# A change to a kernel

A Trainium2 kernel in raw Bass. Each change is traced through the code before it is run; then its result is given, and at the end why.

## The inputs

From the reference program:

~~~python
kernel_name = 'mk_macaron_d4_jaxref_r8_9ecdd6'
~~~

The reference program's inputs, by name, type and shape:

~~~text
L0_attn_x: float32 [4, 512, 128]
L0_attn_wq: float32 [128, 128]
L0_attn_bq: float32 [128]
L0_attn_wu: float32 [128, 128]
L0_attn_bu: float32 [128]
L0_ffn_router_w: float32 [128, 8]
L0_ffn_w0_kernel: float32 [8, 128, 688]
L0_ffn_w1_kernel: float32 [8, 128, 688]
L0_ffn_wo_kernel: float32 [8, 688, 128]
L1_attn_attention_mask: int32 [4, 512]
L1_attn_Wk: float32 [128, 128]
L1_attn_bk: float32 [128]
L1_attn_Wka: float32 [128, 128]
L1_attn_bka: float32 [128]
L1_attn_Wv: float32 [128, 128]
L1_attn_bv: float32 [128]
L1_attn_gamma: float32 [128]
L1_attn_beta: float32 [128]
L1_ffn_w1_w: float32 [512, 128]
L1_ffn_w1_s: float32 [512]
L1_ffn_w2_w: float32 [512, 128]
L1_ffn_w2_s: float32 [512]
L1_ffn_h1_w: float32 [512, 512]
L1_ffn_h1_s: float32 [512]
L1_ffn_h2_w: float32 [512, 512]
L1_ffn_h2_s: float32 [512]
L1_ffn_w3_w: float32 [128, 512]
L1_ffn_w3_s: float32 [128]
L2_attn_Wq: float32 [128, 128]
L2_attn_bq: float32 [128]
L2_attn_Wk: float32 [128, 128]
L2_attn_bk: float32 [128]
L2_attn_Wv: float32 [128, 128]
L2_attn_bv: float32 [128]
L2_attn_Wo: float32 [128, 128]
L2_attn_bo: float32 [128]
L2_ffn_Wr: float32 [128, 8]
L2_ffn_br: float32 [8]
L2_ffn_W_up: float32 [4, 128, 341]
L2_ffn_b_up: float32 [4, 341]
L2_ffn_W_down: float32 [8, 341, 128]
L2_ffn_b_down: float32 [8, 128]
L3_attn_w_q: float32 [128, 128]
L3_attn_w_k: float32 [128, 128]
L3_attn_w_v: float32 [128, 128]
L3_attn_w_o: float32 [128, 128]
L3_ffn_Wr: float32 [128, 8]
L3_ffn_br: float32 [8]
L3_ffn_W1: float32 [8, 128, 512]
L3_ffn_b1: float32 [8, 512]
L3_ffn_W2: float32 [8, 512, 256]
L3_ffn_b2: float32 [8, 256]
L3_ffn_W3: float32 [8, 256, 128]
L3_ffn_b3: float32 [8, 128]
~~~

## The kernel

This version passes the check below. Parts that the changes do not touch are left out, as marked.

~~~python
from contextlib import ExitStack
import numpy as np
import concourse.bass as bass
from concourse import mybir
ALU = mybir.AluOpType
ACT = mybir.ActivationFunctionType
F32 = mybir.dt.float32
BF16 = mybir.dt.bfloat16
F32R = mybir.dt.float32r
I32 = mybir.dt.int32
U32 = mybir.dt.uint32
X = mybir.AxisListType.X
EPS = 1e-5
NT = 16
CHUNKS = 4
# ... lines 16 to 20 left out
class Signal:
    def __init__(self, sem):
        self.sem, self.n, self.value, self.counted = sem, 0, {}, False
    def tick(self, *key):
        self.n += 1
        self.value[key] = self.n
        return self.sem, 1
# ... lines 28 to 31 left out
    def at(self, *key):
        return self.sem, self.value[key] if self.counted else 1
    def now(self):
        return self.sem, self.n
class Queue:
    def __init__(self, e, counting=False):
        self.e, self.passed, self.counting = e, {}, counting
    def wait_ge(self, sem, value):
        if value and self.passed.get(sem.name, 0) < value:
            self.passed[sem.name] = value
            self.e.wait_ge(sem, value)
class Counting:
    def __getattr__(self, name):
        return lambda *a, **k: self
class Stage:
    def __init__(self, pe, act, dve, pool, sp, banks=None, free=None):
# ... lines 48 to 59 stand in the diff
    e.matmul(o, l[0], r[0], start=start, stop=False)
    e.matmul(o, l[0], r[1], start=False, stop=False)
    return e.matmul(o, l[1], r[0], start=False, stop=stop)
def build(nc, ins, out):
    ctx = ExitStack()
    with ctx:
        signals = []
        def signal(name):
            signals.append(Signal(ctx.enter_context(nc.semaphore(name))))
            return signals[-1]
        sb = lambda n, s, d=F32: ctx.enter_context(nc.sbuf_tensor(n, s, d))
        wide = [ctx.enter_context(nc.psum_tensor(f"bank{i}", [128, 1024], F32))[:, :] for i in range(4)]
        bank = [wide[i // 2][:, i % 2 * 512:i % 2 * 512 + 512] for i in range(8)]
# ... lines 73 to 80 left out
        st = sb("st", [128, NT, 6])
# ... lines 82 to 85 left out
        def take(name, n, dt=F32):
            size = -(-n * (2 if dt == BF16 else 4) // 64) * 64
            a = nc.sbuf_base
            for lo, hi in sorted(mem["used"]):
                if a < hi and a + size > lo:
                    a = hi
            assert a + size <= nc.sbuf_top, (name, n, a + size, nc.sbuf_top)
            mem["n"] += 1
            mem["used"].append((a, a + size))
            return nc.alloc_sbuf_tensor_at(f"{name}{mem['n']}", [128, n], dt, offset=a)[:, :]
# ... lines 96 to 103 left out
        def cF(name):
            a, b = CF_AT[name]
            return cf[:, a:b]
# ... lines 107 to 109 left out
        ident, iota = cF("ident"), cF("iota")
        identb, tri, onesb = cB("ident"), cB("tri"), cB("ones")
# ... lines 112 to 117 left out
        pre_in = [signal("pre_in0"), signal("pre_in1")]
        step, steppool = signal("dve_step"), signal("pool_step")
        stage_end = signal("stage_end")
        xsum, var, rstd, xn_vector, xn_scalar = (signal(n) for n in ("xsum", "var", "rstd", "xn_vector", "xn_scalar"))
        feat, xt_set, route_mm, logits = (signal(n) for n in ("feat", "xt_set", "route_mm", "logits"))
        exp_set = signal("exp_set")
        w_hi, w_set, w_lo, x_hi, x_set, x_lo = (signal(n) for n in ("w_hi", "w_set", "w_lo", "x_hi", "x_set", "x_lo"))
        mask_set, rank, slot_set, one_hot, dispatched = (signal(n) for n in ("mask_set", "rank", "slot_set", "one_hot", "dispatched"))
        up_done, gelu_set, down_done, y_done = (signal(n) for n in ("up_done", "gelu_set", "down_done", "y_done"))
        def transpose(e, o, i):
            p = i.shape[0]
            return e.transpose(o, i, ident[0:p, 0:p] if i.dtype == F32 else identb[0:p, 0:p])
        def tile_key(m, t):
            return (m, t // 4) if t % 4 == 3 else (m, t // 4, t % 4)
        def scalar_norm(m):
            return m in (1, 5, 7, 9, 10)
        def xn_set(m):
            return xn_scalar if scalar_norm(m) else xn_vector
        def stats_dve(q, m, c):
            e = q.e
            for t in range(4 * c, 4 * c + 4):
                a = e.bn_stats(st[:, t, :], x[:, t, :])
            a.then_inc(*step.tick())
            q.wait_ge(*step.now())
            for t in range(4 * c, 4 * c + 4):
                a = e.bn_aggr(mv[:, t, :], st[:, t, :])
            a.then_inc(*var.tick(m, c))
        def stats_pool(q, m, c):
            e, k = q.e, slice(4 * c, 4 * c + 4)
            def chain(a):
                a.then_inc(*steppool.tick())
                q.wait_ge(*steppool.now())
            def root(r, v):
                chain(e.tensor_scalar(r, v, EPS, None, ALU.add))
                return e.tensor_tensor(r, r, cF("mhalf")[:, k], ALU.pow)
            q.wait_ge(*const_in.at())
            q.wait_ge(*var.at(m, c))
            if m == 4:
                chain(root(rs[:, k], mv[:, k, 1]))
                chain(e.tensor_tensor(sq[:, k], mv[:, k, 1], rs[:, k], ALU.mult))
                chain(e.tensor_tensor(sq[:, k], sq[:, k], rs[:, k], ALU.mult))
                chain(root(sq[:, k], sq[:, k]))
                e.tensor_tensor(rs[:, k], rs[:, k], sq[:, k], ALU.mult).then_inc(*rstd.tick(m, c))
            elif scalar_norm(m):
                e.tensor_scalar(nb[:, k], mv[:, k, 0], -1.0, None, ALU.mult)
                chain(root(rs[:, k], mv[:, k, 1]))
                e.tensor_tensor(nb[:, k], nb[:, k], rs[:, k], ALU.mult).then_inc(*rstd.tick(m, c))
            else:
                root(rs[:, k], mv[:, k, 1]).then_inc(*rstd.tick(m, c))
        def norm_dve(q, m, c):
            if not scalar_norm(m):
                q.wait_ge(*rstd.at(m, c))
                for t in range(4 * c, 4 * c + 4):
                    a = q.e.tensor_scalar(XN[m % 2][:, t, 0:128], x[:, t, :], mv[:, t, 0:1], rs[:, t:t + 1], ALU.subtract, ALU.mult)
                a.then_inc(*xn_vector.tick(m, c))
        def norm_act(q, m, c):
            if scalar_norm(m):
                q.wait_ge(*rstd.at(m, c))
                for t in range(4 * c, 4 * c + 4):
                    a = q.e.activation(XN[m % 2][:, t, 0:128], x[:, t, :], ACT.Identity, bias=nb[:, t:t + 1], scale=rs[:, t:t + 1])
# ... lines 178 to 186 left out
        def features_act(q, m, c, stage):
            q.wait_ge(*feat.at(m, c))
            q.e.copy(XT[m % 2][:, c * 512:(c + 1) * 512], bank[stage.banks[c]]).then_inc(*xt_set.tick(m, c))
        def finish_pe(q, m, c, stage, pre):
            if m < LAST:
                if c == 3:
                    pre.pe(q)
                if m != 4 and c >= 2:
                    features_pe(q, m, c - 2, stage)
        def finish_act(q, m, c, stage, pre):
            if m < LAST:
                if c > 0:
                    norm_act(q, m, c - 1)
                if c == 3 and m != 4:
                    pre.act(q)
                if m != 4 and c >= 2:
                    features_act(q, m, c - 2, stage)
                    pre.halve_act(q, c - 2)
        def finish_dve(q, m, c, pre, ready=None):
            if m < LAST:
                if c == 3:
                    pre.dve(q)
                if c > 0:
                    norm_dve(q, m, c - 1)
                q.wait_ge(*(ready or xsum.at(m, c)))
                stats_dve(q, m, c)
        def finish_pool(q, m, c, pre):
            if m < LAST:
                stats_pool(q, m, c)
                if c == 3:
                    pre.pool(q)
                if c >= 2:
                    pre.halve_pool(q, c - 2)
        def finish_sp(q, m, c):
            if m == LAST:
                q.wait_ge(*xsum.at(m, c))
                q.e.dma_start(o_dram[:, 4 * c:4 * c + 4, :], x[:, 4 * c:4 * c + 4, :]).then_inc(*out_done.land())
        def begin_pe(q, m, stage, pre):
# ... lines 225 to 227 left out
            if pre.route is not None:
                stage.free(q, "logits")
                q.wait_ge(*pre_in[m % 2].at(m if pre.loaded is None else pre.loaded))
            for c in range(CHUNKS):
                if c >= 2:
                    features_pe(q, m, c, stage)
                if pre.route is not None:
                    q.wait_ge(*xt_set.at(m, c))
                    for t in range(4 * c, 4 * c + 4):
                        a = e.matmul(bank[stage.banks["logits"]][:, t * 8:t * 8 + 8], XT[m % 2][:, t * 128:(t + 1) * 128],
                                     pre.route, start=True, stop=True)
            if pre.route is not None:
                a.then_inc(*route_mm.tick(m))
        def begin_act(q, m, stage, pre):
            norm_act(q, m, 3)
            if m == 4:
                pre.act(q)
                return
            for c in (2, 3):
                features_act(q, m, c, stage)
            pre.halve_act(q, 2)
            if pre.route is not None:
# ... lines 250 to 257 stand in the diff
        def barrier(q, m, between=None):
            q.e.drain().then_inc(*stage_end.tick(m))
            if between is not None:
                between(q)
            q.wait_ge(stage_end.sem, 5 * (m + 1))
        def router_dve(q, n, lg, raw, tmp, mx):
            e = q.e
# ... lines 265 to 270 left out
            e.reciprocal(mx, mx).then_inc(*step.tick())
            q.wait_ge(*step.now())
            e.tensor_tensor(raw, tmp, bc8(mx), ALU.mult).then_inc(*step.tick())
            q.wait_ge(*step.now())
        def router_act(q, n, tmp):
            q.wait_ge(*step.at("shifted", n))
            q.e.activation(tmp, tmp, ACT.Exp, bias=0.0, scale=1.0).then_inc(*exp_set.tick(n))
        def argmax_dve(q, v, m, mx, tmp, vm):
# ... lines 279 to 283 left out
            e.tensor_tensor(tmp, tmp, te3(cF("ridx")), ALU.mult).then_inc(*step.tick())
# ... lines 285 to 295 left out
        def pre_l0(m):
# ... lines 297 to 302 left out
            def halve_act(q, c):
                q.wait_ge(*xn_set(m).at(m, c))
                q.e.copy(part(hi, c), part(xn, c)).then_inc(*x_hi.tick(m, c))
            def halve_pool(q, c):
                q.wait_ge(*x_hi.at(m, c))
                q.e.tensor_tensor(part(lo, c), part(xn, c), part(hi, c).bitcast(F32), ALU.subtract).then_inc(*x_lo.tick(m, c))
            return Pre(sp, (hi, lo), route=rw, halve_act=halve_act, halve_pool=halve_pool)
        def l0_ffn(n, pre, prepare):
            m = n + 1
            RING = 10
            xs = pre.buf
            first = len(mem["used"])
            w_in = [[twin("w", size) for size in (FH + 64, 640)] for _ in range(3)]
            wh = [[take("wh", size, F32R) for size in (FH + 64, 640)] for _ in range(2)]
            w_out = [twin("wo", 768) for _ in range(2)]
            woh = [take("woh", 768, F32R) for _ in range(2)]
            qr = [take("q", 512) for _ in range(4)]
# ... lines 320 to 327 left out
            d = [take("d", 512, F32R) for _ in range(8)]
            d += [z[:, i * 512:(i + 1) * 512] for z in (XTr[n % 2], XNr[n % 2]) for i in range(4)]
            both = take("xd", 8 * 1024, F32R)
            eoT = [take("eoT", 1024) for _ in range(2)]
# ... lines 332 to 349 left out
            def pe(q):
# ... lines 351 to 466 left out
                for c in range(CHUNKS):
                    if c >= 2:
                        q.wait_ge(*xsum.at(m, c - 2))
                        combine(c, 0, 4).then_inc(*y_done.tick(n, c))
                    finish_pe(q, m, c, stage, nxt)
            def act(q):
                e = q.e
                q.wait_ge(*step.at("shifted", n))
                e.activation(ex, diff, ACT.Exp, bias=0.0, scale=1.0).then_inc(*exp_set.tick(n))
                def split_in(i, k):
# ... lines 477 to 479 left out
                    e.copy(wh[i % 2][k], w_in[i % 3][k][0]).then_inc(*w_hi.tick(n, i, k))
                def split_out(i):
# ... lines 482 to 485 left out
                    e.copy(woh[i % 2][0:48, 640:], w_out[i % 2][0][0:48, 640:]).then_inc(*w_hi.tick(n, i, "out"))
# ... lines 487 to 506 left out
                def place(use):
                    if use[0] == "turn":
                        t = use[1]
                        q.wait_ge(*turned.at(n, t))
                        e.copy(d[t], bank[7]).then_inc(*ct_set.tick(n, t))
                    elif use[0] == "gates":
                        for h in range(2):
                            q.wait_ge(*rank.at(n, "gates", h))
                            e.copy(eoq[h], bank[6 + h]).then_inc(*ct_set.tick(n, "gates", h))
                    elif use[0] == "eo":
                        k, r = use[1:]
                        q.wait_ge(*gates_set.at(n, k, r))
                        e.copy(eo[:, k, 4 * r:4 * r + 4, 0, :], eoq[r].rearrange("p (g n) -> p g n", g=4)).then_inc(*eo_hi.tick(n, k, r))
# ... lines 520 to 541 left out
            def dve(q):
# ... lines 543 to 582 left out
                e.scalar_tensor_tensor(G[:, :, 0:8], ex, 0.5, bc8(mx), ALU.mult, ALU.mult).then_inc(*gates_set.tick(n, "tokens"))
                def product(i, f):
# ... lines 585 to 587 left out
                    e.tensor_tensor(v, v, up_bank(i, f)[1] if f < 5 else up_bank(i, f)[0][64:112, :], ALU.mult).then_inc(*mul_set.tick(n, i, f))
# ... lines 589 to 599 left out
                def weigh(k, r, p):
# ... lines 601 to 605 left out
                    e.tensor_tensor(eoq[r].rearrange("p (g n) -> p g n", g=4), p.rearrange("p (g n) -> p g n", g=4),
                                    gs[:, 4 * r:4 * r + 4, k:k + 1].to_broadcast([128, 4, 128]), ALU.mult).then_inc(*gates_set.tick(n, k, r))
# ... lines 608 to 640 left out
                for c in range(CHUNKS):
                    y = wide[c % 2].rearrange("p (t z n) -> p t z n", t=4, z=2)
                    xc = x[:, 4 * c:4 * c + 4, :]
                    q.wait_ge(*y_done.at(n, c))
                    chain(e.tensor_tensor(xc, xc, y[:, :, 0, :], ALU.add))
                    e.tensor_tensor(xc, xc, y[:, :, 1, :], ALU.add).then_inc(*xsum.tick(m, c))
# ... lines 647 to 724 left out
        def pre_l1(m):
# ... lines 726 to 744 left out
            def act(q):
                q.wait_ge(*pre_in[m % 2].at(m))
                for s in raw:
                    q.e.copy(W[s][0], raw[s]).then_inc(*w_hi.tick(m, s))
# ... lines 749 to 756 left out
        def l1_ffn(n, pre, prepare):
# ... lines 758 to 780 left out
            def pe(q):
                e = q.e
                def claim(use):
# ... lines 784 to 818 left out
            def act(q):
                e = q.e
                def halve_x(c):
                    if c >= 2:
                        q.wait_ge(*l1_b.at(n, c - 2, 3))
                    e.copy(xx[c % 2][0], xT[:, c * 512:(c + 1) * 512]).then_inc(*x_hi.tick(n, c))
                def claim(s, c, f):
# ... lines 826 to 834 left out
                def up(c):
                    for f in range(4):
                        t = claim("up", c, f)
                        q.wait_ge(*up_done.at(n, c, f))
                        e.activation(t, bank[place["a", c, f]], ACT.Silu, bias=0.0, scale=sc[:, 0, f:f + 1]).then_inc(*gelu_set.tick(n, "a", c, f))
                        h = refill("up", c)
                        q.wait_ge(*l1_q.at(n, "b", c, f))
                        e.copy(h[:, f * 512:(f + 1) * 512], t).then_inc(*l1_h_hi.tick(n, c, f))
                    if c + 1 < CHUNKS:
                        halve_x(c + 1)
                def h1(c):
                    for f in range(4):
                        t = claim("h1", c, f)
                        q.wait_ge(*l1_mid.at(n, "h1", c, f))
                        e.activation(t, bank[place["h1", c, f]], ACT.Gelu, bias=0.0, scale=sc[:, 2, f:f + 1]).then_inc(*gelu_set.tick(n, "h1", c, f))
                        g = refill("h1", c)
                        q.wait_ge(*gelu_set.now())
                        e.copy(g[:, f * 512:(f + 1) * 512], t).then_inc(*l1_g_hi.tick(n, c, f))
                def h2(c):
                    for f in range(4):
# ... lines 855 to 857 left out
                        e.activation(last[c % 2][:, f, :], bank[place["h2", c, f]], ACT.Gelu, bias=0.0,
# ... lines 859 to 869 left out
            def dve(q):
# ... lines 871 to 874 left out
                def lower(i, f, t, done):
                    s = slice(f * 512, (f + 1) * 512)
                    e.tensor_tensor(hr[i][1][:, s], t, hr[i][0][:, s].bitcast(F32), ALU.subtract).then_inc(*done)
                def up(c):
                    for f in range(4):
# ... lines 880 to 882 left out
                        e.scalar_tensor_tensor(t, bank[place["b", c, f]], sc[:, 1, f:f + 1], t, ALU.mult, ALU.mult).then_inc(*l1_q.tick(n, "b", c, f))
# ... lines 884 to 892 left out
                def down(c):
                    for j in range(4):
# ... lines 895 to 897 left out
                        e.scalar_tensor_tensor(y, bank[place["down", c, j]][:, 0:128], 0.5, s3, ALU.mult, ALU.mult).then_inc(*step.tick(n, "down", c, j))
                        q.wait_ge(*step.now())
                        e.tensor_tensor(x[:, t, :], x[:, t, :], y, ALU.add).then_inc(*xsum.tick(*tile_key(m, t)))
                    finish_dve(q, m, c, nxt)
# ... lines 902 to 914 left out
            def pool(q):
                q.wait_ge(*x_set.at(n, 2))
                for k in range(4):
                    nxt.early(q, k)
                for c in range(CHUNKS):
                    finish_pool(q, m, c, nxt)
            def sp(q):
                nxt.sp(q)
                for c in range(CHUNKS):
                    finish_sp(q, m, c)
                nxt.late(q)
            def free(q, what):
                if what == "logits":
                    q.wait_ge(*xsum.at(m, 3))
                elif what >= 2:
                    q.wait_ge(*xt_set.at(m, what - 2))
# ... lines 931 to 940 stand in the diff
            for c in range(CHUNKS):
                uses += [("x", c), ("k", c), ("v", c), ("w", c)]
                uses += [("o", c - 2)] if c > 1 else []
            uses += [("o", 2), ("o", 3)]
            place, before = turns(uses, 5)
            def sp(q):
                for o, s in ((wk, "WkT1"), (wka, "WkaT1"), (wv, "WvT1")):
                    q.e.dma_start(o, ins[s]).then_inc(*pre_in[m % 2].land(m))
                for i, s in enumerate(("gamma", "beta", "bk", "bka", "bv")):
                    q.e.dma_start(cols[:, i:i + 1], ins["L1_attn_" + s].rearrange("(p a) -> p a", a=1)).then_inc(*pre_in[m % 2].land(m))
# ... lines 951 to 958 stand in the diff
                q.wait_ge(*xn_set(m).at(m, c))
                for j in range(4):
                    a = transpose(q.e, p[:, j * 128:(j + 1) * 128], xn[:, 4 * c + j, :])
                a.then_inc(*w4_turn.tick(c))
            def turn_act(q, c):
                q.wait_ge(*pre_in[m % 2].at(m))
                q.wait_ge(*w4_turn.at(c))
                q.e.activation(xT[:, c * 512:(c + 1) * 512], bank[place["x", c]], ACT.Identity, bias=cols[:, 1:2],
                               scale=cols[:, 0:1]).then_inc(*w4_xt.tick("x", c))
            def project_pe(q, c):
                s = slice(c * 512, (c + 1) * 512)
                q.wait_ge(*pre_in[m % 2].at(m))
                p = claim(q, ("k", c))
                q.wait_ge(*w4_xt.at("x", c))
                q.e.matmul(p, wk, xT[:, s], start=True, stop=True).then_inc(*key_mm.tick("k", c))
                p = claim(q, ("v", c))
                q.e.matmul(p, wv, xT[:, s], start=True, stop=True).then_inc(*key_mm.tick("v", c))
                p = claim(q, ("w", c))
                q.wait_ge(*key_set.at("k", c))
                q.e.matmul(p, wka, keys[c % 2], start=True, stop=True).then_inc(*key_mm.tick("w", c))
            def project_act(q, c):
                s = slice(c * 512, (c + 1) * 512)
                q.wait_ge(*pre_in[m % 2].at(m))
                if c >= 2:
                    q.wait_ge(*kk_set.at(c - 2))
                q.wait_ge(*key_mm.at("k", c))
                q.e.activation(keys[c % 2], bank[place["k", c]], ACT.Identity, bias=cols[:, 2:3], scale=1.0).then_inc(*key_set.tick("k", c))
                q.wait_ge(*key_mm.at("v", c))
                q.e.activation(vals[:, s], bank[place["v", c]], ACT.Identity, bias=cols[:, 4:5], scale=1.0).then_inc(*key_set.tick("v", c))
                q.wait_ge(*step.at("bias"))
                q.wait_ge(*key_mm.at("w", c))
                q.e.activation(kw[:, s], bank[place["w", c]], ACT.Exp, bias=cols[:, 3:4], scale=128 ** -0.5).then_inc(*key_set.tick("w", c))
            def project_pool(q, c):
                s = slice(c * 512, (c + 1) * 512)
                q.wait_ge(*key_set.at("w", c))
                q.e.tensor_tensor(kk[:, s], kw[:, s], keys[c % 2], ALU.mult).then_inc(*kk_set.tick(c))
            def pe(q):
                q.wait_ge(*xsum.at(m, 3))
# ... lines 997 to 1015 stand in the diff
                def add(c):
# ... lines 1017 to 1024 stand in the diff
                        turn_pe(q, c + 1)
                        project_pe(q, c + 1)
                    if c > 0:
# ... lines 1028 to 1060 stand in the diff
                        add(c - 1)
                add(CHUNKS - 1)
            def pool(q):
                for c in range(CHUNKS):
                    if c + 1 < CHUNKS:
                        project_pool(q, c + 1)
                    if c > 0:
                        finish_pool(q, m, c - 1, nxt)
                finish_pool(q, m, CHUNKS - 1, nxt)
            def sp(q):
# ... lines 1071 to 1073 left out
                nxt.late(q)
# ... lines 1075 to 1084 left out
        def pre_l2(m):
            hi, lo = XNr[1 - m % 2], XTr[1 - m % 2]
            cut = lambda z, c: z[:, c * 512:(c + 1) * 512]
            def halve_act(q, c):
                q.wait_ge(*xt_set.at(m, c))
                q.e.copy(cut(hi, c), cut(XT[m % 2], c)).then_inc(*x_hi.tick(m, c))
            def halve_pool(q, c):
                q.wait_ge(*x_hi.at(m, c))
                q.e.tensor_tensor(cut(lo, c), cut(XT[m % 2], c), cut(hi, c).bitcast(F32), ALU.subtract).then_inc(*x_lo.tick(m, c))
            if m == L2_SECOND:
                return Pre(lambda q: None, l2_kept["buf"] + ((hi, lo),), route=l2_kept["wr"], halve_act=halve_act, halve_pool=halve_pool,
                           loaded=L2_FIRST)
# ... lines 1097 to 1113 left out
            def early(q, k):
                e = q.e
                q.wait_ge(*pre_in[m % 2].at(m))
                if k == 0:
                    e.tensor_copy(wuh, wu).then_inc(*w_lo.tick(m, "up high"))
                    q.wait_ge(*w_lo.now())
                    for g in range(4):
                        o = slice(g * FM, (g + 1) * FM)
                        a = e.tensor_tensor(wul[:, o], wu[:, o], wuh[:, o].bitcast(F32), ALU.subtract)
                    a.then_inc(*w_lo.tick(m, "up"))
                else:
                    r, o = slice(0, 128 if k < 3 else 86), slice((k - 1) * 1024, k * 1024)
                    e.tensor_copy(wdh[r, o], wd[r, o]).then_inc(*w_lo.tick(m, "down high", k))
                    q.wait_ge(*w_lo.now())
                    for h in range(2):
                        o = slice((k - 1) * 1024 + h * 512, (k - 1) * 1024 + h * 512 + 512)
# ... lines 1130 to 1132 left out
            l2_kept["buf"] = (wrb, bu, (wuh, wul), (wdh, wdl))
            return Pre(sp, l2_kept["buf"] + ((hi, lo),), route=wr, early=early, halve_act=halve_act, halve_pool=halve_pool, loaded=m)
        def l2_ffn(n, pre, prepare):
# ... lines 1136 to 1164 left out
            def pe(q):
# ... lines 1166 to 1180 left out
                def up(i, f):
# ... lines 1182 to 1188 left out
                    mm3(e, bank[k % 3][0:fn, :], part(whu, slice(None), slice(o, o + fn)),
                        part(xs, slice(None), cut)).then_inc(*up_done.tick(n, i, f))
# ... lines 1191 to 1217 left out
            def act(q):
                e = q.e
                router_act(q, n, tmp)
                def up(i, f):
# ... lines 1222 to 1226 left out
                    e.activation(z, bank[up_at[i, f] % 3][0:fn, :], ACT.Silu, bias=bu[0:fn, i % 4, f:f + 1]).then_inc(*gelu_set.tick(n, i, f))
                    if i >= 3:
                        q.wait_ge(*down_done.at(n, i - 3, 3))
                    q.wait_ge(*w_lo.at(n, "ones"))
                    q.wait_ge(*gelu_set.now())
                    e.copy(hl[i % 3][0][0:fn, o], z).then_inc(*l2_m_hi.tick(n, i, f))
                def save(i, p):
                    q.wait_ge(*down_done.at(n, i, 2 * p + 1))
                    e.copy(ysb[i][:, p * 512:(p + 1) * 512], y_bank(i, p)).then_inc(*l2_y.tick(n, i, p))
# ... lines 1236 to 1244 left out
            def dve(q):
# ... lines 1246 to 1272 left out
                e.tensor_tensor_scan(pref, cF("onesrow")[:, 0:128], eqT, 0.0, ALU.mult, ALU.add)
# ... lines 1274 to 1277 left out
                e.scalar_tensor_tensor(pref, gtT, 0.5, rawT, ALU.mult, ALU.mult).then_inc(*gate_set.tick(n))
                q.wait_ge(*counted.at(n, "gates"))
                chain(e.tensor_copy(gate, te3(bank[3][:, 0:128])))
                for i in range(16):
                    c, g = i // 4, i % 4
                    for h in range(2):
                        for j in range(4):
# ... lines 1285 to 1290 left out
                            e.scalar_tensor_tensor(x[:, t, :], y[:, h * 128:h * 128 + 128], gate[:, t, 2 * g + h:2 * g + h + 1], x[:, t, :],
                                                   ALU.mult, ALU.add).then_inc(*l2_add.tick(n, i, h, j))
                    if g == 3:
                        finish_dve(q, m, c, nxt, ready=l2_add.at(n, i, 1, 3))
            def pool(q):
                e = q.e
                for h, l in hl:
                    one = cF("onesrow")[64:128, :]
                    e.tensor_tensor(l[64:128, 1024:1536], one, one, ALU.subtract)
                    e.tensor_copy(h[64:128, 1024:1536], one).then_inc(*w_lo.tick(n, "ones"))
# ... lines 1301 to 1339 left out
        def l2_attn(n, pre, prepare):
# ... lines 1341 to 1357 left out
            def pe(q):
                e = q.e
                def claim(use):
# ... lines 1361 to 1402 left out
            def act(q):
                e = q.e
                def project(c):
                    q.wait_ge(*lin_neg.at("q", c))
                    e.activation(tq[:, sl(c)], tq[:, sl(c)], ACT.Exp, bias=0.0).then_inc(*pr_eq.tick(c))
                    q.wait_ge(*lin_neg.at("k", c))
                    e.activation(tk[:, sl(c)], tk[:, sl(c)], ACT.Exp, bias=0.0).then_inc(*pr_ek.tick(c))
                project(0)
                for c in range(CHUNKS):
# ... lines 1412 to 1414 left out
                    e.copy(o[:, sl(c)], bank[place["read", c]]).then_inc(*lin_o.tick(c))
# ... lines 1416 to 1418 left out
            def dve(q):
# ... lines 1420 to 1438 left out
                def outer(c):
                    q.wait_ge(*lin_outer.at(c))
                    e.tensor_tensor(kv[:, c * 128:(c + 1) * 128], bank[place["outer", c]][:, 0:128], cF("blockdiag"), ALU.mult).then_inc(*lin_kv.tick(c))
                def add(c):
                    xc = x[:, 4 * c:4 * c + 4, :]
                    q.wait_ge(*lin_out.at(c))
                    q.wait_ge(*pr_bias.at(c))
                    e.tensor_tensor(xc, xc, r4(bank[place["out", c]]), ALU.add).then_inc(*xsum.tick(m, c))
# ... lines 1447 to 1461 left out
            def pool(q):
                e = q.e
                def project(c):
# ... lines 1465 to 1467 left out
                    xc = x[:, 4 * c:4 * c + 4, :]
                    q.wait_ge(*xn_set(n).at(n, c))
                    q.wait_ge(*pre_in[n % 2].at(n))
                    e.tensor_tensor(xc, xc, bc4(bob), ALU.add).then_inc(*pr_bias.tick(c))
# ... lines 1472 to 1484 left out
            def free(q, what):
                if what == "logits":
                    q.wait_ge(*xsum.at(m, 3))
# ... lines 1488 to 1501 left out
        def pre_l3(m):
# ... lines 1503 to 1509 left out
            def halve_act(q, c):
                q.wait_ge(*xn_set(m).at(m, c))
                q.e.copy(cut(hi, c), xn(c)).then_inc(*x_hi.tick(m, "in", c))
            def halve_pool(q, c):
# ... lines 1514 to 1516 left out
        def l3_ffn(n, pre, prepare):
# ... lines 1518 to 1527 left out
            n8, cum, n8b = take("n8", 8), take("cum", 8), take("n8b", 8)
# ... lines 1529 to 1550 left out
            def claim(q, use):
# ... lines 1552 to 1610 left out
            def act(q):
                e = q.e
                def weights(i):
                    q.wait_ge(*ex_load[i % 4].at(n, i))
                    e.copy(wh[i % 2][0][0], wb[i % 4][0]).then_inc(*w_hi.tick(n, i, 1))
                    if i >= 2:
                        q.wait_ge(*down_done.at(n, i - 2, 1))
                    e.copy(wh[i % 2][1][0], wb[i % 4][1].rearrange("p k n -> p (k n)")).then_inc(*w_hi.tick(n, i, 2))
                def fetch(i):
# ... lines 1620 to 1624 left out
                    e.copy(xr[i % 2][0], place["fetch", i, 0][:, 0:256]).then_inc(*x_hi.tick(n, i))
# ... lines 1626 to 1652 left out
            def dve(q):
# ... lines 1654 to 1668 left out
                chain(e.tensor_tensor_scan(cum, cF("onesrow")[:, 0:8], n8, 0.0, ALU.mult, ALU.add))
# ... lines 1670 to 1722 left out
                for c in range(CHUNKS):
                    xc, yc = (z[:, 4 * c:4 * c + 4, :].rearrange("p t n -> p (t n)") for z in (x, yg))
                    q.wait_ge(*y_back[c].at(n))
                    e.scalar_tensor_tensor(xc, yc, 0.5, xc, ALU.mult, ALU.add).then_inc(*xsum.tick(m, c))
# ... lines 1727 to 1819 left out
        def constant_rows(q, i, n, qq, kk):
            rows = ins["key_rows0" if n == 1 else "key_rows3"]
            q.e.dma_start(kk[72:72 + rows.shape[0], :].bitcast(F32), rows).then_inc(*rows_in[i].land(n))
            q.e.dma_start(qq[72:96, :].bitcast(F32), rows[0:24]).then_inc(*rows_in[i].land(n))
        def pre_attention(kind, m):
# ... lines 1825 to 1833 left out
            qq, kk, src = take("qq", 8192, BF16), take("kk", 8192, BF16), take("ks", 8192, BF16)
# ... lines 1835 to 1845 left out
            def act(q):
                q.wait_ge(*qk_mm.at(m, 0))
                q.e.activation(full, bank[7], ACT.Identity, bias=bcol, scale=1.0).then_inc(*qk_full.tick(m, 0))
                q.wait_ge(*qk_rem.at(m, 0))
                q.e.copy(parts[1], rem).then_inc(*qk_second.tick(m, 0))
                q.wait_ge(*qk_rest.at(m, 0))
                q.e.copy(parts[2], rem).then_inc(*qk_third.tick(m, 0))
# ... lines 1853 to 1860 left out
            def late(q):
# ... lines 1862 to 1864 left out
            def issue(q):
# ... lines 1866 to 1875 left out
        def attention(kind, n, pre, prepare):
# ... lines 1877 to 1989 left out
            def pe(q):
# ... lines 1991 to 2004 left out
                def stage_a(t, u):
                    qq, kk = pieces[(t // 4) % 2]
                    b, half = u // 2, u % 2
                    pieces_ready(q, t)
                    for j in range(2):
                        p = bank[place_a["a", t, u, j]]
                        f = before_a["a", t, u, j]
                        if f:
                            q.wait_ge(*(xsum.at(m, f[1]) if f[0] == "out" else (at_max if f[0] == "a" else at_oT).at(n, *f[1:])))
# ... lines 2014 to 2017 left out
                def put(t, b):
                    pt = mpt[t % 3].rearrange("p (b z) -> p b z", b=16)
                    p = claim_m(q, ("place", t, b))
                    q.wait_ge(*at_split.at(n, t))
                    for k in range(4):
                        a = e.matmul(p[96:K, k * 128:(k + 1) * 128], pt[:, b * 4 + k, :], identb, start=True, stop=True)
                    a.then_inc(*at_place.tick(n, t, b))
                def values(t):
                    kk = pieces[(t // 4) % 2][1]
# ... lines 2027 to 2033 left out
                def stage_b(t, u):
                    qq, kk = pieces[(t // 4) % 2]
# ... lines 2036 to 2114 left out
            def act(q):
                e = q.e
                def project(i, k):
                    rem, parts, full = sbuf[i]
                    if k == 0:
                        q.wait_ge(*qk_mm.at(n, i))
                        if kind == 0:
                            q.wait_ge(*pre_in[n % 2].at(n))
                            e.activation(full, bank[place_p["proj", i]], ACT.Identity, bias=bcol, scale=1.0).then_inc(*qk_full.tick(n, i))
                        else:
                            e.copy(parts[0], bank[place_p["proj", i]]).then_inc(*qk_high.tick(n, i))
                    elif k == 2:
                        q.wait_ge(*(run_rem if kind == 0 else qk_rem).at(n, i))
                        e.copy(parts[1], rem).then_inc(*qk_second.tick(n, i))
                    elif k == 4:
                        if kind == 0:
                            q.wait_ge(*run_rest.at(n, i))
                            e.copy(parts[2], rem).then_inc(*qk_third.tick(n, i))
                def put(t, b):
                    i_ = bank[7][96:K, :]
                    if kind == 0:
                        i_ = i_.rearrange("p (c t) -> p c t", c=16)
                    q.wait_ge(*at_place.at(n, t, b))
                    e.copy(queries(pieces[(t // 4) % 2][0][96:K], t, b), i_).then_inc(*at_mrow.tick(n, t, b))
                def values(t):
# ... lines 2140 to 2142 left out
                    e.copy(vq[t % 2], bank[7]).then_inc(*at_v.tick(n, t))
# ... lines 2144 to 2154 left out
                def turn(c, p):
# ... lines 2156 to 2158 left out
                    e.copy(otr[c % 2], p).then_inc(*at_oT.tick(n, c))
                for i, k in proj:
                    project(i, k)
                if kind == 3:
                    q.wait_ge(*ve_one.at(n))
                    for t in range(NT):
                        q.wait_ge(*ve_mm.at(n, t))
                        e.copy(ve[:, t, :, 0:8], bank[place_p["v", t]][:, 0:128].rearrange("p (h d) -> p h d", h=16)).then_inc(*ve_set.tick(n, t))
# ... lines 2167 to 2187 left out
            def dve(q):
# ... lines 2189 to 2215 left out
                def split(t):
# ... lines 2217 to 2222 left out
                    e.tensor_scalar(p0, v(mxa[t % 3]), -1.0, None, ALU.mult).then_inc(*step.tick())
                    q.wait_ge(*step.now())
                    e.scalar_tensor_tensor(v(mneg), v(mxa[t % 3]), -1.0, p0, ALU.mult, ALU.subtract).then_inc(*step.tick())
# ... lines 2226 to 2229 left out
                def close(t):
# ... lines 2231 to 2236 left out
                    e.reciprocal(rcs[t % 2], o.rearrange("p (c m) -> p c m", m=32)[:, :, 8]).then_inc(*at_rc.tick(n, t))
                def add(c, p):
                    xc = x[:, 4 * c:4 * c + 4, :]
# ... lines 2240 to 2242 left out
                    e.tensor_tensor(xc, xc, p.rearrange("p (t n) -> p t n", t=4), ALU.add).then_inc(*xsum.tick(m, c))
# ... lines 2244 to 2268 left out
            def pool(q):
                e = q.e
                def close(t):
                    dst = osb[:, t, :].rearrange("p (c d) -> p c d", d=8) if kind == 0 else osb[:, :, t * 8:t * 8 + 8]
                    q.wait_ge(*at_rc.at(n, t))
                    e.tensor_tensor(dst, ot[t % 2].rearrange("p (c m) -> p c m", m=32)[:, :, 0:8],
                                    rcs[t % 2].unsqueeze(2).to_broadcast([128, 16, 8]), ALU.mult).then_inc(*at_norm.tick(n, t))
                def add_bias(c):
                    xc = x[:, 4 * c:4 * c + 4, :]
                    q.wait_ge(*pre_in[n % 2].at(n))
                    e.tensor_tensor(xc, xc, bub.unsqueeze(1).to_broadcast([128, 4, 128]), ALU.add).then_inc(*at_bias.tick(n, c))
# ... lines 2280 to 2312 left out
            def sp(q):
# ... lines 2314 to 2341 left out
                else:
                    for side in range(2):
                        for j, ready in enumerate((qk_high, qk_second, run_third)):
                            q.wait_ge(*ready.at(n, 4 * side + 3))
# ... lines 2346 to 2366 left out
                nxt.late(q)
# ... lines 2368 to 2379 left out
        def prepare(m):
            if m == LAST:
                return Pre(lambda q: None, None)
# ... lines 2383 to 2387 left out
        nxt = first_pre = prepare(0)
# ... lines 2389 to 2394 left out
        def pe_program(q):
            for c in range(CHUNKS):
                finish_pe(q, 0, c, start, first_pre)
            begin_pe(q, 0, start, first_pre)
# ... lines 2399 to 2404 left out
        def act_program(q):
            for c in range(CHUNKS):
                finish_act(q, 0, c, start, first_pre)
            begin_act(q, 0, start, first_pre)
            barrier(q, 0)
            for n, (s, nxt) in enumerate(stages):
                s.act(q)
                if n + 1 < LAST:
                    begin_act(q, n + 1, s, nxt)
                    barrier(q, n + 1)
        def dve_program(q):
            q.wait_ge(*constb_in.at())
# ... lines 2417 to 2428 stand in the diff
                finish_pool(q, 0, c, first_pre)
            begin_pool(q, 0, first_pre)
            barrier(q, 0)
            for n, (s, nxt) in enumerate(stages):
                s.pool(q)
                if n + 1 < LAST:
                    begin_pool(q, n + 1, nxt)
                    barrier(q, n + 1)
        def sp_program(q):
# ... lines 2438 to 2442 left out
            first_pre.sp(q)
            barrier(q, 0)
            for n, (s, nxt) in enumerate(stages):
# ... lines 2446 to 2450 left out
                if n + 1 < LAST:
                    barrier(q, n + 1, nxt.issue)
# ... lines 2453 to 2460 left out
        def _(e):
            sp_program(Queue(e))
        @block.gpsimd
        def _(e):
            pool_program(Queue(e))
        @block.scalar
        def _(e):
            act_program(Queue(e))
        @block.vector
        def _(e):
            dve_program(Queue(e))
        @block.tensor
        def _(e):
            pe_program(Queue(e))
def constants():
    f, b = {}, {}
    r = np.arange(128)
    f["ident"] = np.eye(128)
# ... lines 2479 to 2483 left out
    f["onesrow"] = np.ones((128, 512))
# ... lines 2485 to 2487 left out
    b["ident"] = np.eye(128)
    b["tri"] = r[:, None] < r[None, :]
    b["ones"] = np.ones((128, 128))
# ... lines 2491 to 2497 left out
        at, o = {}, 0
# ... lines 2499 to 2554 left out
~~~

## The check

Each version is built for the chip and then run in the instruction-level simulator with its race detector on. The run must end, and the outputs must be finite and agree with the reference within bounds. A version can fail by a data race, a semaphore race, a deadlock, NaN or inf, wrong values, a read of memory that it has not written, or a refusal by the build. The simulator fills memory that was never written with NaN and refuses most reads of bytes that still belong to an earlier tile. The race detector takes semaphore waits and drains, with what follows from them, as order. Queue order serves between TensorE's matmuls and transposes, except in the row-tile case below; on another engine it does not order a compute instruction's write after an earlier compute instruction's read, whatever the distance. It also counts as data races, when nothing orders them, two engines on one PSUM bank and 32-partition quadrant, reads included; two matmuls from different row tiles of one tiling mode into one bank and quadrant; and two Pool instructions in which different Q7 cores both read or both write the same 16 partitions, the cores being counted from each operand's start partition. A wait on an engine's compute instruction covers its earlier compute instructions. Most reads of SBUF or PSUM bytes last written under another tensor's name are refused, padding included.

## Change 1, to the kernel above

~~~diff
--- before.py
+++ after.py
@@ -48,12 +48,12 @@
         self.pe, self.act, self.dve, self.pool, self.sp = pe, act, dve, pool, sp
         self.banks, self.free = banks, free
 class Pre:
-    def __init__(self, sp, buf, pe=None, act=None, dve=None, pool=None, late=None, issue=None, route=None, early=None, halve_act=None, halve_pool=None, loaded=None):
+    def __init__(self, sp, buf, pe=None, act=None, dve=None, pool=None, late=None, issue=None, route=None, early=None, halve_act=None, halve_pool=None, loaded=None, closing_dve=None):
         nothing = lambda q: None
         none = lambda q, c: None
         self.sp, self.buf, self.route, self.loaded = sp, buf, route, loaded
         self.early, self.halve_act, self.halve_pool = (f or none for f in (early, halve_act, halve_pool))
-        self.pe, self.act, self.dve, self.pool, self.late, self.issue = (f or nothing for f in (pe, act, dve, pool, late, issue))
+        self.pe, self.act, self.dve, self.pool, self.late, self.issue, self.closing_dve = (f or nothing for f in (pe, act, dve, pool, late, issue, closing_dve))
 def turns(uses, n):
     return ({u: i % n for i, u in enumerate(uses)}, {u: uses[i - n] if i >= n else None for i, u in enumerate(uses)})
 def mm3(e, o, l, r, start=True, stop=True):
@@ -250,8 +250,9 @@
                 q.wait_ge(*route_mm.at(m))
                 q.e.copy(lg_sb[:, :], bank[stage.banks["logits"]][:, 0:128]).then_inc(*logits.tick(m))
             pre.halve_act(q, 3)
-        def begin_dve(q, m):
+        def begin_dve(q, m, pre):
             norm_dve(q, m, 3)
+            pre.closing_dve(q)
         def begin_pool(q, m, pre):
             for c in (2, 3):
                 pre.halve_pool(q, c)
@@ -931,10 +932,12 @@
             stage = Stage(pe, act, dve, pool, sp, {0: 6, 1: 7, 2: 6, 3: 7, "logits": 0}, free)
             return stage, nxt
         w4_turn, w4_xt, key_mm, key_set = (signal(n) for n in ("w4_turn", "w4_xt", "key_mm", "key_set"))
-        kk_set, pool_set, back_turn = signal("kk_set"), signal("pool_set"), signal("back_turn")
+        kk_set, pool_set, back_sum, x_put = signal("kk_set"), signal("pool_set"), signal("back_sum"), signal("x_put")
         def pre_l1_attn(m):
             wk, wka, wv, cols = take("wk", 128), take("wka", 128), take("wv", 128), take("cols", 5)
             vals, kw, kk = (take(s, 2048) for s in ("vals", "kw", "kk"))
+            cum = [take("cum", 512)]
+            exp_table = take("exp", 1)
             keys = [take("keys", 512) for _ in range(2)]
             xn, xT = XN[m % 2], XT[m % 2]
             uses = []
@@ -951,8 +954,7 @@
             def claim(q, use):
                 b = before[use]
                 if b:
-                    q.wait_ge(*{"x": w4_xt, "k": key_set, "v": key_set, "w": key_set, "o": xsum}[b[0]].at(
-                        *((m + 1, b[1]) if b[0] == "o" else b)))
+                    q.wait_ge(*{"x": w4_xt, "k": key_set, "v": key_set, "w": key_set, "o": x_put}[b[0]].at(*b))
                 return bank[place[use]]
             def turn_pe(q, c):
                 p = claim(q, ("x", c))
@@ -997,19 +999,30 @@
                 turn_pe(q, 0)
                 project_pe(q, 0)
             def act(q):
+                q.wait_ge(*pre_in[m % 2].at(m))
+                q.e.activation(exp_table, cols[:, 0:1], ACT.Exp, bias=0.0)
                 turn_act(q, 0)
                 project_act(q, 0)
             def dve(q):
                 q.wait_ge(*pre_in[m % 2].at(m))
                 q.e.tensor_scalar(cols[:, 3:4], cols[:, 3:4], 128 ** -0.5, None, ALU.mult).then_inc(*step.tick("bias"))
+            def weight_sums(q, c):
+                s = slice(c * 512, (c + 1) * 512)
+                q.wait_ge(*key_set.at("w", c))
+                q.e.tensor_tensor_scan(cum[c], cF("onesrow"), kw[:, s], 0.0, ALU.mult, ALU.add).then_inc(*step.tick())
+                q.wait_ge(*step.now())
+                q.e.reciprocal(cum[c], cum[c]).then_inc(*step.tick("sums", c))
+            def closing_dve(q):
+                weight_sums(q, 0)
             def pool(q):
                 project_pool(q, 0)
-            return Pre(sp, (cols, vals, kw, kk, place, claim, turn_pe, turn_act, project_pe, project_act, project_pool),
-                       pe=pe, act=act, dve=dve, pool=pool)
+            return Pre(sp, (vals, kw, kk, cum, place, claim, turn_pe, turn_act, project_pe, project_act, project_pool, weight_sums),
+                       pe=pe, act=act, dve=dve, pool=pool, closing_dve=closing_dve)
         def l1_attn(n, pre, prepare):
             m = n + 1
-            cols, vals, kw, kk, place, claim, turn_pe, turn_act, project_pe, project_act, project_pool = pre.buf
-            cum, pr = take("cum", 2048), take("pr", 2048)
+            vals, kw, kk, cum, place, claim, turn_pe, turn_act, project_pe, project_act, project_pool, weight_sums = pre.buf
+            pr = take("pr", 2048)
+            cum += [take("cum", 512) for _ in range(3)]
             nxt = prepare(m)
             ones = cF("onesrow")
             def pe(q):
@@ -1017,8 +1030,9 @@
                     p = claim(q, ("o", c))
                     q.wait_ge(*pool_set.at(c))
                     for j in range(4):
-                        a = transpose(q.e, p[:, j * 128:(j + 1) * 128], pr[:, c * 512 + j * 128:c * 512 + (j + 1) * 128])
-                    a.then_inc(*back_turn.tick(c))
+                        q.e.matmul(p[:, j * 128:(j + 1) * 128], ident, x[:, 4 * c + j, :], start=True, stop=False)
+                        a = q.e.matmul(p[:, j * 128:(j + 1) * 128], pr[:, c * 512 + j * 128:c * 512 + (j + 1) * 128], ident, start=False, stop=True)
+                    a.then_inc(*back_sum.tick(c))
                     finish_pe(q, m, c, stage, nxt)
                 for c in range(CHUNKS):
                     if c + 1 < CHUNKS:
@@ -1028,33 +1042,34 @@
                         add(c - 1)
                 add(CHUNKS - 1)
             def act(q):
+                def put(c):
+                    q.wait_ge(*back_sum.at(c))
+                    q.e.copy(x[:, 4 * c:4 * c + 4, :].rearrange("p t n -> p (t n)"), bank[place["o", c]]).then_inc(*x_put.tick("o", c))
+                    q.wait_ge(*x_put.now())
                 for c in range(CHUNKS):
                     if c + 1 < CHUNKS:
                         turn_act(q, c + 1)
                         project_act(q, c + 1)
                     if c > 0:
+                        put(c - 1)
                         finish_act(q, m, c - 1, stage, nxt)
+                put(CHUNKS - 1)
                 finish_act(q, m, CHUNKS - 1, stage, nxt)
             def dve(q):
                 e = q.e
                 def pool_keys(c):
                     s = slice(c * 512, (c + 1) * 512)
-                    q.wait_ge(*key_set.at("w", c))
-                    e.tensor_tensor_scan(cum[:, s], ones, kw[:, s], 0.0, ALU.mult, ALU.add).then_inc(*step.tick())
+                    if c > 0:
+                        weight_sums(q, c)
+                    q.wait_ge(*step.at("sums", c))
+                    q.wait_ge(*kk_set.at(c))
+                    e.tensor_tensor(kk[:, s], kk[:, s], cum[c], ALU.mult).then_inc(*step.tick())
                     q.wait_ge(*step.now())
-                    e.reciprocal(cum[:, s], cum[:, s]).then_inc(*step.tick())
+                    e.tensor_tensor_scan(cum[c], ones, kk[:, s], 0.0, ALU.mult, ALU.add).then_inc(*step.tick())
                     q.wait_ge(*step.now())
-                    q.wait_ge(*kk_set.at(c))
-                    e.tensor_tensor(kk[:, s], kk[:, s], cum[:, s], ALU.mult).then_inc(*step.tick())
-                    q.wait_ge(*step.now())
-                    e.tensor_tensor_scan(cum[:, s], ones, kk[:, s], 0.0, ALU.mult, ALU.add).then_inc(*step.tick())
-                    q.wait_ge(*step.now())
-                    e.tensor_tensor(pr[:, s], cum[:, s], vals[:, s], ALU.mult).then_inc(*pool_set.tick(c))
+                    e.tensor_tensor(pr[:, s], cum[c], vals[:, s], ALU.mult).then_inc(*pool_set.tick(c))
                 def add(c):
-                    xc = x[:, 4 * c:4 * c + 4, :].rearrange("p t n -> p (t n)")
-                    q.wait_ge(*back_turn.at(c))
-                    e.tensor_tensor(xc, xc, bank[place["o", c]], ALU.add).then_inc(*xsum.tick(m, c))
-                    finish_dve(q, m, c, nxt)
+                    finish_dve(q, m, c, nxt, ready=x_put.at("o", c))
                 for c in range(CHUNKS):
                     pool_keys(c)
                     if c > 0:
@@ -2417,12 +2432,12 @@
             q.e.tensor_copy(cb[:, :], cb0).then_inc(*step.tick("consts"))
             for c in range(CHUNKS):
                 finish_dve(q, 0, c, first_pre, ready=x_in[c].at())
-            begin_dve(q, 0)
+            begin_dve(q, 0, first_pre)
             barrier(q, 0)
             for n, (s, nxt) in enumerate(stages):
                 s.dve(q)
                 if n + 1 < LAST:
-                    begin_dve(q, n + 1)
+                    begin_dve(q, n + 1, nxt)
                     barrier(q, n + 1)
         def pool_program(q):
             for c in range(CHUNKS):
~~~

### Trace

1. Hunks in order.
 - `Pre` gains `closing_dve`, defaulting to `nothing`.
 - `begin_dve` takes `pre` and calls it after `norm_dve(q, m, 3)`.
 - `back_turn` is replaced by `back_sum` and `x_put`.
 - `cum` becomes a list of four [128,512] tiles, the first taken in `pre_l1_attn`. `exp_table` [128,1] is new.
 - `claim` waits on `x_put` for "o".
 - `act` in the pre gets an early Exp, and `weight_sums` is new.
 - PE `add` uses two matmuls per 128 columns in place of a transpose.
 - ACT `put` writes x, and DVE `add` only does statistics.
 - The two `begin_dve` calls pass a pre.

2. Values of PE `add`. For each j, `matmul(p_j, ident, x[:, 4c+j, :], start=True)` gives identᵀ·x = x, tokens by features. `matmul(p_j, pr[:, block], ident, start=False)` gives prᵀ, also tokens by features. The sum is what DVE used to form. `ident` and both operands are F32 in SBUF, and the output is 128 fp32 columns inside one bank.

3. Does `start=True` for j=1 spoil j=0? The Trainium skill's PSUM page says the flag clears written-bits over the whole bank and leaves data. The order is j0 start, j0 add, j1 start, j1 add. By the time j1 clears the bits, group 0 needs no more accumulation. Its 128 columns keep their sums, and only one group is ever open.

4. Who wrote x before PE reads it? `pe` of the pre opens with `q.wait_ge(*xsum.at(m, 3))`, and the barrier of stage m follows with drains on all five engines. `pr` is guarded by `pool_set.at(c)`.

5. The new x write on ACT. `put(c)` waits `back_sum.at(c)`, ticked by the last matmul of chunk c, so PE's reads of x are over. The DVE reads of x in `norm_dve(4, c)` and `stats_dve(4, c)` lie before DVE's drain in `barrier`. x chunk c is then read by `stats_dve(5, c)`, after `ready=x_put.at("o", c)`. `norm_act(5, c)` comes after `rstd`, which follows `var`. `put` also waits on its own `x_put.now()`.

6. Banks, from `turns(uses, 5)`:
 - x0 0, k0 1, v0 2, w0 3
 - x1 4, k1 0, v1 1, w1 2
 - x2 3, k2 4, v2 0, w2 1, o0 2
 - x3 3, k3 4, v3 0, w3 1, o1 2
 - o2 3, o3 4

 Predecessors of the o entries are w1, o0, x3 and k3. Only o1 has an "o" predecessor, and `x_put.at("o", 0)` takes the tuple `*b` = ("o", 0), the same key `put` ticks. The others wait on ACT's `key_set` or `w4_xt`. No write meets an open read.

7. Could ACT's new role close a cycle?
 - c=0: ACT does turn 1 and project 1.
 - c=1: ACT does turn 2, project 2, `put(0)`. PE does turn 2, project 2, add(0). `add(0)` needs `pool_set` 0, which needs DVE `pool_keys(0)`, with no ACT need beyond chunk 0.
 - c=2: ACT does turn 3, project 3, `put(1)`, then `norm_act(5, 0)`, which needs `rstd(5,0)`. That comes from Pool after DVE `add(0)`, which waits only `x_put` 0. PE `add(1)` claims o1 after `x_put` 0, already given.
 - c=3: `put(2)`, then `norm_act(5,1)` and `features_act(5,0)`. PE's `features_pe(5,0)` needs xn 0, set one trip earlier.
 - Last: `put(3)` needs PE `add(3)`, which follows `finish_pe(5,2)`. DVE's `pool_keys(3)` precedes its `add(2)`, so `pool_set` 3 does not wait on ACT's last puts.

 Every wait points at something issued earlier. `project_act(2)` waits `kk_set(0)` from `pre.pool`, and `project_act(3)` waits `kk_set(1)`, Pool's first trip. Neither needs a put.

8. `closing_dve` at stage 4. DVE waits `key_set.at("w", 0)` before its own drain. That needs ACT `pre.act` in `begin_act`, before ACT's barrier. It also needs PE `pre.pe` at `finish_pe` c=3, whose xn chunk 0 came from `norm_dve(4,0)` inside `finish_dve` c=1. `step.at("bias")` is ticked in `pre.dve`, at `finish_dve` c=3, before `begin_dve`. So nothing that ACT awaits lies behind DVE's new wait. Other pres get `nothing`, and `begin_dve` is never called with the LAST pre.

9. `cum` in the scan. `weight_sums(c)`: scan into `cum[c]` after key_set w c, wait, reciprocal, tick ("sums", c). `pool_keys` waits for that and `kk_set(c)`, multiplies, waits, overwrites `cum[c]` by the second scan, waits, forms `pr`. Each same-engine read-after-write and write-after-read has a semaphore between. For c=0 the sums come from `closing_dve`, and `if c > 0` avoids a repeat; c=3 calls it in place. Both scans start at 0.0 per 512 tokens, as the removed lines did.

10. Does `weight_sums` see four tiles? `cum += [...]` extends the list unpacked from `pre.buf`, the same object the closure in `pre_l1_attn` holds. `cum[1]` to `cum[3]` exist when the programs are emitted, so there is no IndexError.

11. The early Exp reads `cols[:, 0:1]` after `pre_in` and writes `exp_table`, which nobody reads. DVE's scaling of column 3 touches other bytes; the real bias read waits `step.at("bias")`.

12. Does any wait still name `xsum.at(5, c)`? In the printed code finish_sp uses it only at LAST, and the l1 pre waits on `xsum` at m=4, ticked by the previous stage. `free` of l1_attn (within 1075 to 1084) is left out, so it cannot be checked. A missing key there would stop the build. The printed l2_ffn adds likewise tick `l2_add` instead of `xsum`.

13. Space: inside l1_attn cum is 4×2048 = 8192 bytes, as before, plus 64. During the previous stage `cum[0]` and `exp_table` add 2112 bytes. The total there cannot be formed. The semaphore count rises by one; the total likewise is not printed.

14. Precision: the residual now passes a multiply by 1 and sums with zeros in fp32 before the PSUM add. The skill gives fp32 accumulation but not the product's exact rounding. `begin_pe` already multiplies the fp32 XT for routing, and any difference should be tiny.

15. Weighing: no race, cycle or value fault follows from the printed lines. The riskiest access is ACT's write of x in `put`, closed by `q.wait_ge(*back_sum.at(c))` with `ready=x_put.at("o", c)` downstream. The remaining doubt is the unseen `free` and the previous stage's space, both leading to H. The forecast is a pass.

Verdict before the run: it passes the check (chance of passing: 85 in 100).

### Result

The version passed the check. It also gave the right result on a Trainium2 chip.

## Why change 1 passed

A near version failed with a data race:

~~~text
PsumBankConflict: PSUM bank conflict (core 0): DVE READ(bank1) and the earlier Activation READ(bank1) both use PSUM bank 2, partitions 0-31, and nothing orders them: the earlier instruction is Activation instruction #758 and engine DVE is only synchronized with Activation instructions through #755.
Prior Instruction I-5078 : ACT TensorCopy wait:S[back_sum]>=1 out=[dt.float32@x_set:[[2048, 128], [1, 512]]] in=[dt.float32@bank1_set:[[1024, 128], [1, 512]]]  update:S[x_put]++1
Current Instruction I-9411 : DVE BNStats wait:S[back_sum]>=1 out=[dt.float32@st_set:[[96, 128], [1, 6]]] in=[dt.float32@bank1_set:[[1024, 128], [1, 128]]] 
~~~

From that version to this one:

~~~diff
--- before.py
+++ after.py
@@ -134,8 +134,8 @@
         def xn_set(m):
             return xn_scalar if scalar_norm(m) else xn_vector
-        def stats_dve(q, m, c, of=None):
+        def stats_dve(q, m, c):
             e = q.e
             for t in range(4 * c, 4 * c + 4):
-                a = e.bn_stats(st[:, t, :], x[:, t, :] if of is None else of[:, t % 4 * 128:t % 4 * 128 + 128])
+                a = e.bn_stats(st[:, t, :], x[:, t, :])
             a.then_inc(*step.tick())
             q.wait_ge(*step.now())
@@ -203,5 +203,5 @@
                     features_act(q, m, c - 2, stage)
                     pre.halve_act(q, c - 2)
-        def finish_dve(q, m, c, pre, ready=None, of=None):
+        def finish_dve(q, m, c, pre, ready=None):
             if m < LAST:
                 if c == 3:
@@ -210,5 +210,5 @@
                     norm_dve(q, m, c - 1)
                 q.wait_ge(*(ready or xsum.at(m, c)))
-                stats_dve(q, m, c, of)
+                stats_dve(q, m, c)
         def finish_pool(q, m, c, pre):
             if m < LAST:
@@ -1070,5 +1070,5 @@
                     e.tensor_tensor(pr[:, s], cum[c], vals[:, s], ALU.mult).then_inc(*pool_set.tick(c))
                 def add(c):
-                    finish_dve(q, m, c, nxt, ready=back_sum.at(c), of=bank[place["o", c]])
+                    finish_dve(q, m, c, nxt, ready=x_put.at("o", c))
                 for c in range(CHUNKS):
                     pool_keys(c)
~~~

The change moves the residual sum into PSUM. The easiest break is at its evacuation: ACT's `put(c)` copies `bank[place["o", c]]` into x, and DVE needs the same numbers for `bn_stats`. DVE's `add(c)` calls `finish_dve(q, m, c, nxt, ready=x_put.at("o", c))`, and `stats_dve` reads `x[:, t, :]`. DVE therefore starts after ACT's copy has completed, and it reads SBUF.

The near version passed `ready=back_sum.at(c), of=bank[place["o", c]]`. ACT's copy and DVE's BNStats then both waited only for `S[back_sum]>=1`. Both read bank 2, the bank of o0, and DVE was synchronized with ACT only through #755 while the copy was #758. The message names this pair. The rule is the check's and the PSUM page's: two engines on one bank and quadrant must be ordered, reads included.

The other sides hold too. `q.wait_ge(*back_sum.at(c))` puts ACT's write of x after PE's reads of x, and `claim` makes o1 wait for `x_put` of o0 before PE reuses bank 2. Each accumulation group closes before the next `start=True`, so clearing the bank's bits loses no sum.

The trace in hindsight. The forecast was right. Step 5 decided it, with `put` after `back_sum` and the statistics after `x_put`; step 6 closed the reuse of bank 2. The trace did not spell out that two reads of one bank would also conflict, but the order it found excludes that. Step 12 left the omitted `free` open, step 13 left space and the semaphore count open, and step 14 guessed that the rounding difference is tiny. The pass settles these for the check, and the right result on the chip agrees for this kernel.

To carry over. When an accumulated result is copied out of PSUM by one engine and also used by another, check that the second waits for the copy and reads the SBUF result, or that the two reads of the bank are ordered, since two unordered reads of one bank and quadrant already conflict.
